# A change to a kernel

A Trainium2 kernel in raw Bass. Each change is traced through the code before it is run; then its result is given, and at the end why.

## The inputs

From the reference program:

~~~python
kernel_name = 'mk_gnn_resnorm_d1_gnn_r8_930787'
_drawn_inputs = setup_inputs
def setup_inputs(seed: int=0):
    np.random.seed(seed)
    _w = jnp.asarray
    def _rec_inputs():
        import jax
        import jax.numpy as jnp
        _gk = jax.random.key(seed)
        x = -0.0003713 + 1 * jax.random.normal(jax.random.fold_in(_gk, 1), (6250, 128), jnp.float32)
        _s = jax.random.randint(jax.random.fold_in(_gk, 2), (100000,), 0, 6250, jnp.int32)
        _d = jax.random.randint(jax.random.fold_in(_gk, 3), (100000,), 0, 6250, jnp.int32)
        _loop = jnp.arange(6250, dtype=jnp.int32)
        src = jnp.concatenate([_s, _d, _loop])
        dst = jnp.concatenate([_d, _s, _loop])
        _o = jnp.argsort(dst, stable=True)
        src = src[_o]
        dst = dst[_o]
        edge_attr_128 = 0.000189758 + 1.00013 * jax.random.normal(jax.random.fold_in(_gk, 11), (206250, 128), jnp.float32)
        return (x, src, dst, edge_attr_128)
    x, src, dst, edge_attr_128 = _rec_inputs()
    def _L0_gnn_setup():
        import jax, jax.numpy as jnp
        import numpy as np
        EPS = 1e-05
        key = jax.random.key(seed)
        ks = jax.random.split(key, 10)
        N, E, D = (12500, 50000, 128)
        H = 2 * D
        x = jax.random.normal(ks[0], (N, D), dtype=jnp.float32)
        edge_index = jax.random.randint(ks[1], (2, E), 0, N, dtype=jnp.int64)
        edge_attr = jax.random.normal(ks[2], (E, D), dtype=jnp.float32)
        s = 1.0 / np.sqrt(D)
        W1 = jax.random.uniform(ks[3], (D, H), jnp.float32, -s, s)
        b1 = jnp.zeros((H,), jnp.float32)
        W2 = jax.random.uniform(ks[4], (H, D), jnp.float32, -1.0 / np.sqrt(H), 1.0 / np.sqrt(H))
        b2 = jnp.zeros((D,), jnp.float32)
        ln_w = jnp.ones((D,), jnp.float32)
        ln_b = jnp.zeros((D,), jnp.float32)
        gn_w = jnp.ones((D,), jnp.float32)
        gn_b = jnp.zeros((D,), jnp.float32)
        gn_ms = jnp.ones((D,), jnp.float32)
        return {'x': x, 'edge_index': edge_index, 'edge_attr': edge_attr, 'W1': W1, 'b1': b1, 'W2': W2, 'b2': b2, 'ln_w': ln_w, 'ln_b': ln_b, 'gn_w': gn_w, 'gn_b': gn_b, 'gn_ms': gn_ms}
    _L0_gnn_all = _L0_gnn_setup()
    _L0_gnn_in = {k: v for k, v in _L0_gnn_all.items() if k in ('W1', 'b1', 'W2', 'b2', 'ln_w', 'ln_b', 'gn_w', 'gn_b', 'gn_ms')}
    del _L0_gnn_all
    return {'x': x, 'src': src, 'dst': dst, 'edge_attr_128': edge_attr_128, 'L0_gnn_W1': _L0_gnn_in['W1'], 'L0_gnn_b1': _L0_gnn_in['b1'], 'L0_gnn_W2': _L0_gnn_in['W2'], 'L0_gnn_b2': _L0_gnn_in['b2'], 'L0_gnn_ln_w': _L0_gnn_in['ln_w'], 'L0_gnn_ln_b': _L0_gnn_in['ln_b'], 'L0_gnn_gn_w': _L0_gnn_in['gn_w'], 'L0_gnn_gn_b': _L0_gnn_in['gn_b'], 'L0_gnn_gn_ms': _L0_gnn_in['gn_ms']}
def setup_inputs(seed=0):
    import zlib
    import numpy as np
    out = dict(_drawn_inputs(seed))
    spreads = {'L0_gnn_b1': (0.0, 0.8),
     'L0_gnn_b2': (0.0, 0.8),
     'L0_gnn_ln_w': (1.0, 0.6),
     'L0_gnn_ln_b': (0.0, 0.8),
     'L0_gnn_gn_w': (1.0, 0.2),
     'L0_gnn_gn_b': (0.0, 0.1),
     'L0_gnn_gn_ms': (1.0, 0.2)}
    factors = {}
    for name, (base, spread) in spreads.items():
        noise = np.random.default_rng([zlib.crc32(name.encode()), seed]).standard_normal(out[name].shape)
        drawn = base * np.exp(spread * noise) if base else spread * noise
        out[name] = jnp.asarray(drawn.astype(out[name].dtype))
    for name, factor in factors.items():
        out[name] = (out[name] * factor).astype(out[name].dtype)
    return out
~~~

## The kernel

This version passes the check below. Parts that the changes do not touch are left out, as marked.

~~~python
from contextlib import ExitStack
import concourse.bass as bass
from concourse import mybir
ALU = mybir.AluOpType
ACT = mybir.ActivationFunctionType
F32 = mybir.dt.float32
F32R = mybir.dt.float32r
BF16 = mybir.dt.bfloat16
I32 = mybir.dt.int32
I16 = mybir.dt.int16
AX_X = mybir.AxisListType.X
P = 128
EPS = 1e-5
TILES = 16
GROUP = P * TILES
WINDOW = 72
HALF = TILES // 2
# ... lines 18 to 23 stand in the diff
STRIDE = 16
CHUNK = 250
PAIRS = CHUNK // PAIR
BATCH = 25
BATCHES = PAIRS // BATCH
# ... lines 29 to 31 left out
BANKS = PAIRS // BANK
BPB = BATCH // BANK
CREDIT = BPB + 1
RING = 3
SHIFT = 7
DST_SHIFT = 13
# ... lines 38 to 44 stand in the diff
BLOCK = 4
def gnn_kernel(nc, x, src, dst, edge_attr, W1, b1, W2, b2, ln_w, ln_b, gn_w, gn_b, gn_ms, out):
    N, D = x.shape
    E = src.shape[0]
    H = W1.shape[1]
    HC = H // P
    FULL = E // GROUP
# ... lines 52 to 74 stand in the diff
    assert N <= 1 << DST_SHIFT and 0 < LISTED - E <= P and (ET * SPAN + P) // STRIDE < ROWS and STRIDE == 1 << 4
    listed = nc.dram_tensor("listed", (LISTED,), I32, kind="Internal").ap()
    listed_rows = nc.dram_tensor("listed_rows", (ROWS, P), I32, kind="Internal").ap()
    with ExitStack() as ctx:
        def sb(name, shape, dt=F32):
            return ctx.enter_context(nc.sbuf_tensor(name, shape, dt))
        def psum(name, shape, dt=F32):
            return ctx.enter_context(nc.psum_tensor(name, shape, dt))
        def sem(name):
            return ctx.enter_context(nc.semaphore(name))
        edges = sb("edges", [P, HALVES, HALF * D])
        onehot = sb("onehot", [P, PLACES, HALF * WINDOW])
        counts = sb("counts", [P, NT, CHUNK], F32R)
        x_hi = sb("x_hi", [P, NT, D], F32R)
        x_lo = sb("x_lo", [P, NT, D], F32R)
        LW = P * BP
        KW = KEYS * BP
        pool_m = sb("pool_m", [P, max(2 * NT * D, MARKED * (LW + KW))], BF16)
# ... lines 93 to 96 left out
        x_raw = pool_m[:, 0:2 * NT * D].bitcast(F32)
        xs = x_raw.rearrange("p (t d) -> p t d", d=D)
        behind = pool_m[:, 2 * NT * D:MARKED * (LW + KW)]
        below = behind[:, 0:BELOW * SEARCH * PAIRS].rearrange("p (s v) -> p s v", s=BELOW)
        behind_f = behind.bitcast(F32)
# ... lines 102 to 108 stand in the diff
        h = agg[:, 0:N]
        rows_f = agg[:, 0:GROUP]
# ... lines 111 to 120 stand in the diff
        par = sb("par", [P, 6])
        B2, LNW, LNB, GNW, GNB, GNM = range(6)
        iota_f = sb("iota_f", [P, P])
        prow_i = sb("prow_i", [P, 1], I32)
        prow_f = sb("prow_f", [P, 1])
        pair_i = sb("pair_i", [P, CHUNKS + 1], I32)
        pair_f = sb("pair_f", [P, CHUNKS + 1])
        pair_w = sb("pair_w", [P, CHUNKS + 1])
        tile_end_i = sb("tile_end_i", [P, SETS], I32)
        tile_end = sb("tile_end", [P, SETS])
        tile_f = sb("tile_f", [P, CHUNKS + 1])
        tile_rows = sb("tile_rows", [P, CHUNKS + 1, 2], I32)
        tile_slot = sb("tile_slot", [P, 2], I32)
# ... lines 134 to 156 left out
        wide = sb("wide", [P, 2])
        flag_i = sb("flag_i", [1, 1], I32)
        sums = sb("sums", [WINDOW, D])
        diag = junk[:, :].rearrange("p (k n) -> p k n", k=2)
        edge_dst, edge_src = lo_i[:, 0:TILES], hi_i[:, 0:TILES]
        edge_dst_f = junk[:, 0:TILES]
# ... lines 163 to 167 left out
        eps = [b[0:WINDOW, 0:D] for b in banks[3:6]]
        turned_sum = [b[:, D:D + WINDOW] for b in banks[3:6]]
        turn_ps, sps = banks[6], banks[7]
        KEY0, LO0 = 0, P
# ... lines 172 to 178 stand in the diff
        ends_loaded = sem("ends_loaded")
        src_loaded = sem("src_loaded")
        listed_ready = sem("listed_ready")
        listed_stored = sem("listed_stored")
        table_built = sem("table_built")
# ... lines 184 to 187 left out
        setup = sem("setup")
# ... lines 189 to 192 left out
        agg_zeroed = sem("agg_zeroed")
        pair_row_ready = sem("pair_row_ready")
        below_ready = sem("below_ready")
# ... lines 196 to 201 stand in the diff
        sums_turned = sem("sums_turned")
        edges_added = sem("edges_added")
        tile_staged = sem("tile_staged")
        row_staged = sem("row_staged")
        gathers_begun = sem("gathers_begun")
# ... lines 207 to 240 left out
        h_stats = sem("h_stats")
# ... lines 242 to 255 left out
        out_stored = sem("out_stored")
        HD = HALF * D
        edge_full = edge_attr[0:FULL * GROUP, :].rearrange("(g p j) d -> g p (j d)", p=P, j=TILES)
# ... lines 259 to 269 stand in the diff
                eng.dma_start(edges[0:REST_P, u0 + k, :], edge_rest[:, k * HD:(k + 1) * HD]).then_inc(loaded, 16)
                eng.dma_start(edges[REST_P:REST_P + 1, u0 + k, 0:more],
                              edge_last[:, k * HD:k * HD + more]).then_inc(loaded, 16)
        block = ctx.enter_context(nc.Block())
        @block.sync
        def _(sp):
            sp.wait_ge(rows_padded, 2)
            sp.dma_start(rows_i[0:FULL, :], dst_full).then_inc(dst_loaded, 16)
            sp.dma_start(rows_i[FULL:GROUPS, 0:REST], dst_rest).then_inc(dst_loaded, 16)
# ... lines 279 to 287 stand in the diff
            load_rest(sp, 2, tail_loaded)
            def general(n):
                sp.wait_ge(slots_clear, n + 1)
                sp.sem_inc(passes_begun, 1)
            def load_group(g, n):
                general(n)
                for k in range(2):
                    sp.dma_start(edges[:, k, :], edge_full[g, :, k * HD:(k + 1) * HD]).then_inc(group_loaded, 16)
                for to, a in ((edge_dst, dst), (edge_src, src)):
                    v = a[0:FULL * GROUP].rearrange("(g p j) -> g p j", p=P, j=TILES)
                    sp.dma_start(to[:, :], v[g, :, :]).then_inc(group_loaded, 16)
                for _ in range(4):
                    sp.sem_inc(group_loaded, 16)
            sp.wait_ge(mode_ready, 1)
            with sp.If(sp.value_load(flag_i[0:1, 0:1], min_val=0, max_val=1) > 0):
                with sp.Fori(0, PASSES) as w:
# ... lines 304 to 307 left out
                    for to, a in ((edge_dst, dst), (edge_src, src)):
                        whole = a[rest0:rest0 + REST_P * TILES].rearrange("(p j) -> p j", j=TILES)
                        more = a[rest0 + REST_P * TILES:E].rearrange("(a j) -> a j", a=1)
                        sp.dma_start(to[0:REST_P, :], whole).then_inc(group_loaded, 16)
                        sp.dma_start(to[REST_P:REST_P + 1, 0:REST_E], more).then_inc(group_loaded, 16)
            sp.wait_ge(agg_ready, 1)
            sp.dma_start(xs[:, 0:NT - 1, :], x[0:(NT - 1) * P, :].rearrange("(t p) d -> p t d", p=P)
                         ).then_inc(xs_loaded, 16)
            sp.dma_start(xs[0:LAST, NT - 1, :], x[(NT - 1) * P:N, :]).then_inc(xs_loaded, 16)
            out_blocks = out[0:BLOCKS * BLOCK * P, :].rearrange("(k t p) d -> k p t d", p=P, t=2 * BLOCK)
            with sp.Fori(0, BLOCKS // 2) as k:
                sp.wait_ge(out_ready, 2 * (BLOCK - ACT_TILES) * (k + 1))
                sp.wait_ge(act_out_ready, 2 * ACT_TILES * (k + 1))
                sp.dma_start(out_blocks[k, :, :, :], xs[:, bass.ds(k * (2 * BLOCK), 2 * BLOCK), :]
                             ).then_inc(out_stored, 16)
            sp.wait_ge(out_ready, NT - ACT_TILES * BLOCKS)
            sp.dma_start(out[(NT - 1) * P:N, :], xs[0:LAST, NT - 1, :]).then_inc(out_stored, 16)
            sp.wait_ge(out_stored, 16 * (BLOCKS // 2 + 1))
        @block.gpsimd
# ... lines 327 to 342 stand in the diff
            pool.memset(agg[:, :], 0.0).then_inc(agg_zeroed, 1)
# ... lines 344 to 362 stand in the diff
                    pool.wait_ge(group_loaded, (n + 1) * 128)
                    pool.sem_inc(gathers_begun, 1)
                    for j in range(TILES):
                        pool.indirect_dma_start(edges[:, 2 + j // HALF, (j % HALF) * D:(j % HALF + 1) * D], None, x,
                                                bass.IndirectOffsetOnAxis(edge_src[:, j:j + 1], 0)
                                                ).then_inc(group_gathered, 16)
        @block.scalar
# ... lines 370 to 380 stand in the diff
            act.dma_start(src_rows[FULL:GROUPS, 0:REST], src[FULL * GROUP:E].rearrange("(a e) -> a e", a=1)
                          ).then_inc(src_loaded, 16)
            act.wait_ge(rows_padded, 3)
            act.dma_start(x_raw[:, 0:(NT - 1) * D].rearrange("p (t d) -> p t d", d=D),
                          x[0:(NT - 1) * P, :].rearrange("(t p) d -> p t d", p=P)).then_inc(x_loaded, 16)
            act.dma_start(x_raw[0:LAST, (NT - 1) * D:NT * D], x[(NT - 1) * P:N, :]).then_inc(x_loaded, 16)
            act.dma_start(listed[E:LISTED].rearrange("(a e) -> a e", a=1), no_edges[:, 0:LISTED - E]
                          ).then_inc(listed_stored, 16)
            act.wait_ge(listed_ready, 1)
            act.dma_start(listed[0:FULL * GROUP].rearrange("(g e) -> g e", e=GROUP), src_rows[0:FULL, :]
                          ).then_inc(listed_stored, 16)
            act.dma_start(listed[FULL * GROUP:E].rearrange("(a e) -> a e", a=1), src_rows[FULL:GROUPS, 0:REST]
# ... lines 393 to 399 stand in the diff
                build_table(i)
            for k, a in enumerate((b2, ln_w, ln_b, gn_w, gn_b, gn_ms)):
# ... lines 402 to 404 left out
            for c in range(HC):
                act.dma_start(b1c[:, c:c + 1], column(b1[c * P:(c + 1) * P])).then_inc(weights_loaded, 16)
            act.wait_ge(x_loaded, 32)
            nc.scalar.copy(x_hi[:, :, :], x_raw.rearrange("p (t d) -> p t d", d=D)).then_inc(x_high, 1)
# ... lines 409 to 446 left out
            with act.Fori(0, CHUNKS) as c:
                copy_chunk(c)
            copy_sums(FULL - 1, 0)
            copy_sums(FULL, 1)
            act.wait_ge(mode_ready, 1)
            with act.If(act.value_load(flag_i[0:1, 0:1], min_val=0, max_val=1) > 0):
                with act.Fori(0, PASSES * GROUPS) as n:
                    act.wait_ge(group_summed, n + 1)
                    nc.scalar.copy(sums[:, :], eps[0]).then_inc(group_copied, 1)
            act.wait_ge(weights_loaded, 16 * (2 + HC))
            def relu(u, count):
                act.wait_ge(z_ready, count)
# ... lines 459 to 468 stand in the diff
            act.wait_ge(affine_ready, 1)
            def activate(k, u, free, width):
                if free is not None:
                    act.wait_ge(out_turned, free)
                nc.scalar.activation(gelu[:, u, 0:width], h[:, bass.ds(k * (BLOCK * P), width)],
                                     ACT.Gelu_apprx_tanh, scale=st[:, 10:11], bias=st[:, 12:13]
                                     ).then_inc(act_ready, 1)
            activate(0, 0, None, BLOCK * P)
            activate(1, 1, None, BLOCK * P)
            with act.Fori(1, BLOCKS // 2) as it:
                for u in range(2):
                    activate(it * 2 + u, u, it * 2 + (u - 1), BLOCK * P)
# ... lines 481 to 484 left out
            with act.Fori(0, BLOCKS // OPS) as k:
                for u in range(OPS):
                    for t in range(ACT_TILES):
                        at = bass.ds(k * (OPS * BLOCK) + (u * BLOCK + t), 1)
# ... lines 489 to 492 left out
        def _(pe):
            def search(steps):
                for i in steps:
                    pe.wait_ge(below_ready, i + 1)
                    for c in range(i % 2 * SEARCH, min(CHUNKS, (i % 2 + 1) * SEARCH)):
                        at = (c - i % 2 * SEARCH) * PAIRS
# ... lines 499 to 516 left out
            search(range(DST_AT + 3, 2 * SETS))
            def sum_tiles(u, s, k, tiles):
                oh = onehot[:, u % PLACES, :].rearrange("p (j w) -> p j w", w=WINDOW)
                for j in tiles:
                    last = nc.tensor.matmul(eps[s], oh[:, j, :], edges[:, u, j * D:(j + 1) * D],
                                            start=(k == 0 and j == 0), stop=(k == 1 and j == HALF - 1),
                                            skip_group_check=True)
                if tiles[-1] == HALF - 1:
                    last.then_inc(halves_free, 1)
            def begin_half(g, k, loaded, count):
                pe.wait_ge(onehot_ready, g * 2 + (k + 1))
# ... lines 528 to 533 stand in the diff
                                    ).then_inc(sums_turned, 1)
            def three_groups(r, first=False):
# ... lines 536 to 542 stand in the diff
            for r in range(LEAD0):
                three_groups(r, r == 0)
            with pe.Fori(LEAD0, LEAD - 2) as r:
                three_groups(r)
            def turn_keys(c):
                pe.wait_ge(keys_made, c + 1)
                for at, rows in ((LO0, lo_f), (KEY0, node_f)):
                    last = nc.tensor.transpose(turn_ps[:, at:at + PAIRS], rows[0:PAIRS, :], ident[0:PAIRS, 0:PAIRS])
                last.then_inc(keys_turned, 1)
            turn_keys(0)
            for r in range(LEAD - 2, LEAD):
                three_groups(r)
            def count_chunk(c):
                tiles = HPC * HALF // (BANKS - 1)
                for k in range(BANKS):
# ... lines 558 to 567 left out
                    last.then_inc(banks_done, 1)
                    for t in range((k - 2) * tiles, (k - (k < BANKS - 1)) * tiles, tiles) if k >= 2 else ():
# ... lines 570 to 576 stand in the diff
                    if k == KEYS_AT:
                        pe.wait_ge(keys_ready, c * 2 + 2)
# ... lines 579 to 581 left out
                for q in range(NT):
                    for part in (x_hi, x_lo):
                        last = nc.tensor.matmul(sps[:, 0:CHUNK], part[:, q, :], counts[:, q, :],
                                                start=(q == 0 and part is x_hi), stop=(q == NT - 1 and part is x_lo))
                last.then_inc(chunk_summed, 1)
            pe.wait_ge(x_split, NT // PIECE)
            with pe.Fori(0, CHUNKS) as c:
                count_chunk(c)
            pe.wait_ge(cover_in, 1)
            pe.wait_ge(keys_ready, 2 * (CHUNKS + 1))
# ... lines 592 to 601 left out
            with pe.If(pe.value_load(flag_i[0:1, 0:1], min_val=0, max_val=1) > 0):
                with pe.Fori(0, PASSES * GROUPS) as n:
                    pe.wait_ge(group_marked, n + 1)
                    pe.wait_ge(group_gathered, (n + 1) * (16 * TILES))
                    for i in range(4):
                        oh = onehot[:, i % 2, :].rearrange("p (j w) -> p j w", w=WINDOW)
# ... lines 608 to 615 left out
            pe.wait_ge(weights_loaded, 16 * (2 + HC))
            def up(c, u, free):
                if free is not None:
                    pe.wait_ge(hidden_ready, free)
                for k in range(HC):
                    last = nc.tensor.matmul(zps[u][:, k, 0:CHUNK], w1[:, k * P:(k + 1) * P],
                                            agg[:, bass.ds(c * CHUNK, CHUNK)], start=True, stop=True,
                                            skip_group_check=True)
                last.then_inc(z_ready, 1)
            def down(u, count, free):
                pe.wait_ge(hidden_ready, count)
                if free is not None:
                    pe.wait_ge(h_ready, free)
                for k in range(HC):
                    last = nc.tensor.matmul(hps[u][:, 0:CHUNK], w2[:, k, :], hidden[:, u, k, :],
                                            start=(k == 0), stop=(k == HC - 1))
                last.then_inc(h_summed, 1)
            up(0, 0, None)
            up(1, 1, None)
# ... lines 635 to 645 stand in the diff
                                 start=True, stop=True, skip_group_check=True).then_inc((mean_summed, root_in)[k], 1)
            def turn(u, count, free):
                pe.wait_ge(act_ready, count)
                if free is not None:
                    pe.wait_ge(y_ready, free)
                for t in range(BLOCK):
                    last = nc.tensor.transpose(ops[u][:, t * P:(t + 1) * P], gelu[:, u % 2, t * P:(t + 1) * P],
# ... lines 653 to 656 left out
            with pe.Fori(1, BLOCKS // OPS) as it:
# ... lines 658 to 661 left out
            nc.tensor.transpose(ops[0][0:LAST, 0:P], gelu[:, 0, 0:LAST], ident[:, :]).then_inc(out_turned, 1)
        @block.vector
        def _(dve):
            steps = [0]
            def link(ins, chain, count):
                count[0] += 1
                ins.then_inc(chain, 1)
                dve.wait_ge(chain, count[0])
            link(dve.memset(tile_end_i[:, :], 2 * N), setup, steps)
            dve.engine_nop().then_inc(rows_padded, 1)
            dve.memset(src_rows[96:P, REST:GROUP], 0)
            link(dve.memset(rows_i[96:P, REST:GROUP], -1), setup, steps)
            dve.engine_nop().then_inc(rows_padded, 1)
            dve.memset(no_edges[:, :], NO_EDGE)
            link(dve.memset(x_raw[96:P, (NT - 1) * D:NT * D], 0.0), setup, steps)
            dve.engine_nop().then_inc(rows_padded, 1)
# ... lines 678 to 686 left out
            dve.wait_ge(ends_loaded, 32)
# ... lines 688 to 702 left out
            link(dve.tensor_scalar(pad_f[0:GROUPS, :], rows_f[0:GROUPS, REST:GROUP], 0.0, PAD,
                                   ALU.is_lt, ALU.mult), setup, steps)
            link(dve.tensor_tensor(rows_f[0:GROUPS, REST:GROUP], rows_f[0:GROUPS, REST:GROUP],
                                   pad_f[0:GROUPS, :], ALU.add), setup, steps)
            dve.engine_nop().then_inc(rows_ready, 1)
            search(DST_AT + 1)
            link(dve.tensor_reduce(lo[0:GROUPS, :], rows_f[0:GROUPS, :], AX_X, ALU.min), setup, steps)
            assert steps[0] == ROWS_READ
            search(DST_AT + 2)
            link(dve.tensor_tensor(hi[:, :], hi[:, :], lo[:, :], ALU.subtract), setup, steps)
            dve.tensor_scalar(diag[:, 0, :], ident[:, :], lo[:, 0:1], None, ALU.mult)
            dve.tensor_scalar(diag[:, 1, :], ident[:, :], hi[:, 0:1], None, ALU.mult).then_inc(diag_ready, 1)
# ... lines 715 to 721 stand in the diff
            dve.tensor_copy(base_f[:, :], sps[:, 0:P])
            link(dve.tensor_reduce(wide[:, 0:1], sps[:, P:2 * P], AX_X, ALU.max), setup, steps)
            for q in range(TILES // 4):
                dve.wait_ge(turned, q + 1)
                dve.tensor_tensor(dst_cols[:, q * 4:q * 4 + 4, :],
                                  banks[q][:, :].rearrange("p (j g) -> p j g", g=P)[:, :, 0:GROUPS],
                                  base_f[:, 0:GROUPS].rearrange("p (a g) -> p a g", a=1).to_broadcast([P, 4, GROUPS]),
                                  ALU.subtract).then_inc(setup, 1)
# ... lines 730 to 739 stand in the diff
                return dve.value_load(base_i[0:1, bass.ds(g, 1)], min_val=0, max_val=N - 1)
            def add(g, s, base, chunks=None):
                dve.wait_ge(sums_turned, g + 4)
                dve.wait_ge(edges_added, g + 3)
                if chunks is not None:
                    dve.wait_ge(chunk_added, chunks)
                at = agg[:, bass.ds(base, WINDOW)]
# ... lines 747 to 756 stand in the diff
                at = bass.ds(i * PIECE, PIECE)
                dve.tensor_tensor(x_lo[:, at, :], xs[:, at, :], x_hi[:, at, :].bitcast(F32), ALU.subtract
                                  ).then_inc(x_split, 1)
            for i in range(DST_AT + 5, 2 * SETS):
                search(i)
                if i == DST_AT + 6:
                    dve.memset(tile_f[:, :], 0.0)
                    dve.memset(turned_lo[:, :, :], -1.0)
                    link(dve.memset(turned_key[:, :, :], -1.0), setup, steps)
# ... lines 766 to 772 stand in the diff
            dve.wait_ge(agg_zeroed, 1)
            three_groups(1)
            dve.wait_ge(x_high, 1)
            split_x(0)
# ... lines 777 to 780 left out
            def stage_tile(c):
                dve.tensor_copy(tile_slot[0:PAIRS, :], tile_rows[0:PAIRS, bass.ds(c, 1), :].rearrange(
# ... lines 783 to 792 left out
            def make_keys(c):
# ... lines 794 to 796 left out
                dve.tensor_scalar(lo_i[0:PAIRS, :], w, P - 1, None, ALU.bitwise_and).then_inc(prep, 1)
# ... lines 798 to 802 left out
                dve.scalar_tensor_tensor(junk[0:PAIRS, 0:P], node_f[0:PAIRS, :], -1.0, node_f[0:PAIRS, :],
                                         ALU.add, ALU.mult).then_inc(prep, 1)
                dve.tensor_copy(lo_f[0:PAIRS, :], lo_i[0:PAIRS, :]).then_inc(prep, 1)
                prep_chain(dve.scalar_tensor_tensor(node_f[0:PAIRS, :], node_f[0:PAIRS, :], float(NT), hi_i[0:PAIRS, :],
                                                    ALU.mult, ALU.add), n + 7)
                dve.tensor_scalar(junk[0:PAIRS, 0:P], junk[0:PAIRS, 0:P], 0.0, 0.0, ALU.is_equal, ALU.add,
                                  accum_out=covered[0:PAIRS, bass.ds(c, 1)]).then_inc(keys_made, 1)
                dve.wait_ge(keys_made, c + 1)
            def mark_batch(c, b):
# ... lines 812 to 817 left out
                for rows, to, n in ((turned_lo, mark_lo, P), (turned_key, mark_key, KEYS)):
                    last = dve.tensor_tensor(to[b % MARKED], values[:, 0:n, :],
# ... lines 820 to 835 stand in the diff
            def head(c, chunks):
                g = c * GPC + LEAD * GPC
# ... lines 838 to 870 stand in the diff
            with dve.Fori(1, CHUNKS) as c:
                head(c, c)
                rest(c, c - 1, c * GPC + (LEAD * GPC - 2))
            steps = [0]
            def step(ins):
                link(ins, norm, steps)
            dve.memset(st[:, 21:22], EPS)
            step(dve.memset(st[:, 20:21], 0.0))
            step(dve.tensor_reduce(st[0:PAIRS, 20:21], covered[0:PAIRS, :], AX_X, ALU.add))
# ... lines 880 to 889 stand in the diff
            dve.engine_nop().then_inc(mode_ready, 1)
# ... lines 891 to 897 stand in the diff
                dve.memset(agg[:, :], 0.0).then_inc(agg_clear, 1)
                dve.memset(pass_base[:, :], -float(WINDOW)).then_inc(agg_clear, 1)
                dve.wait_ge(agg_clear, 2)
                with dve.Fori(0, PASSES) as w:
                    dve.tensor_scalar(pass_base[:, :], pass_base[:, :], float(WINDOW), None, ALU.add
                                      ).then_inc(agg_clear, 1)
                    dve.wait_ge(agg_clear, w + 3)
                    dve.sem_inc(passes_begun, 1)
                    with dve.Fori(0, GROUPS) as g:
                        n = w * GROUPS + g
# ... lines 908 to 913 left out
                        for k in range(2):
                            oh = onehot[:, k, :].rearrange("p (j w) -> p j w", w=WINDOW)
                            near_k = edge_dst_f[:, k * HALF:(k + 1) * HALF].rearrange("p (j a) -> p j a", a=1)
                            last = dve.tensor_tensor(oh, window, near_k.to_broadcast([P, HALF, WINDOW]), ALU.is_equal)
                        last.then_inc(group_marked, 1)
                        dve.wait_ge(group_turned, n + 1)
                        at = agg[:, bass.ds(w * WINDOW, WINDOW)]
                        dve.tensor_tensor(at, at, turned_sum[0], ALU.add).then_inc(group_added, 1)
                        dve.wait_ge(group_added, n + 1)
            dve.engine_nop().then_inc(agg_ready, 1)
            dve.wait_ge(params_loaded, 16 * 6)
            def keep(c, u, count):
                hc = h[:, bass.ds(c * CHUNK, CHUNK)]
                dve.wait_ge(h_summed, count)
# ... lines 928 to 938 stand in the diff
            step(dve.bn_aggr(mv[:, :], stats[:, :, :].rearrange("p c s -> p (c s)")))
            dve.tensor_scalar(c(0), m, 1.0 / D, None, ALU.mult).then_inc(mean_in, 1)
            dve.wait_ge(mean_summed, 1)
            step(dve.tensor_tensor(c(2), m, turn_ps[:, 0:1], ALU.subtract))
            step(dve.tensor_tensor(c(3), c(2), c(2), ALU.mult))
            step(dve.tensor_tensor(c(3), c(3), v, ALU.add))
            dve.tensor_scalar(c(1), c(3), 1.0 / D, None, ALU.mult).then_inc(mean_in, 1)
            dve.wait_ge(root_out, 1)
            step(dve.reciprocal(c(4), c(4)))
            step(dve.tensor_tensor(c(5), c(4), par[:, LNW:LNW + 1], ALU.mult))
            step(dve.tensor_scalar(c(6), c(2), c(5), par[:, LNB:LNB + 1], ALU.mult, ALU.add))
            step(dve.tensor_tensor(c(7), c(6), par[:, GNM:GNM + 1], ALU.mult))
# ... lines 951 to 953 left out
            dve.scalar_tensor_tensor(c(9), v, c(9), c(8), ALU.mult, ALU.add).then_inc(root_in, 1)
# ... lines 955 to 962 left out
            dve.engine_nop().then_inc(affine_ready, 1)
            dve.wait_ge(xs_loaded, 32)
            def finish(t0, u, count, tiles, rows):
# ... lines 966 to 968 left out
                dve.scalar_tensor_tensor(y, y, 2.0, got, ALU.mult, ALU.add).then_inc(y_ready, 1)
# ... lines 970 to 975 left out
            dve.memset(lnstats[:, NT - 1, :], 1.0).then_inc(ln, 1)
# ... lines 977 to 985 left out
            dve.wait_ge(ln_stats, NT)
            steps = [1]
# ... lines 988 to 997 left out
            dve.tensor_tensor(rstd[:, :], rstd[:, :], lngap[:, :], ALU.add).then_inc(root_in, 1)
# ... lines 999 to 1005 left out
            dve.engine_nop().then_inc(scales_ready, 1)
# ... lines 1007 to 1032 left out
~~~

## The check

Each version is built for the chip and then run in the instruction-level simulator with its race detector on. The run must end, and the outputs must be finite and agree with the reference within bounds. A version can fail by a data race, a semaphore race, a deadlock, NaN or inf, wrong values, a read of memory that it has not written, or a refusal by the build. The simulator fills memory that was never written with NaN and refuses most reads of bytes that still belong to an earlier tile.

## Change 1, to the kernel above

~~~diff
--- before.py
+++ after.py
@@ -18,6 +18,8 @@
 HALVES = 6
 PLACES = 3
 GPC = 3
+GATHERED = 33
+FIRST = 8
 HPC = 2 * GPC
 PAD = 1.0e6
 PAIR = 2
@@ -38,7 +40,7 @@
 NO_EDGE = (1 << 30) - 1
 KEYS_AT = 20
 BELOW = 3
-SEARCH = 13
+SEARCH = 9
 PIECE = 7
 OPS = 4
 ACT_TILES = 2
@@ -52,23 +54,27 @@
     REST = E - FULL * GROUP
     REST_P, REST_E = REST // TILES, REST % TILES
     GROUPS = FULL + 1
-    CHUNKS = N // CHUNK
+    ALL = N // CHUNK
+    CHUNKS = ALL - FIRST
+    BEGIN = GATHERED * GROUP
     LEAD = (FULL // GPC) - CHUNKS
     LEAD0 = 2
     assert D == P and REST and REST_E > HALF and GROUPS <= P and FULL == (LEAD + CHUNKS) * GPC + 1
-    assert CHUNKS * CHUNK == N and CHUNKS % 2 == 1 and LEAD > LEAD0 + 3
+    assert ALL * CHUNK == N and ALL % 2 == 1 and GATHERED == LEAD + CHUNKS and LEAD > 11
     PASSES = -(-N // WINDOW)
     NT = -(-N // P)
     LAST = N - (NT - 1) * P
     BLOCKS = (NT - 1) // BLOCK
-    assert PIECE * (LEAD - 1) == NT
+    assert NT % PIECE == 0 and BEGIN % (2 * P) == 0 and BEGIN % STRIDE == 0 and GATHERED == 33
     assert BLOCKS * BLOCK == NT - 1 and BLOCKS % 2 == 0
     KEYS = PAIR * NT
     SPAN = 2 * P
     ET = E // SPAN
-    SETS = -(-ET // P)
-    NPAIR = N // PAIR
+    ET0 = BEGIN // SPAN
+    SETS = -(-(ET - ET0) // P)
+    NPAIR = CHUNKS * PAIRS
     ROWS = E // STRIDE + 1
+    ROW0 = BEGIN // STRIDE
     AT_ONCE = 3
     PARTS = LEAD0 * GPC + AT_ONCE
     LISTED = (ROWS - 1) * STRIDE + P
@@ -102,7 +108,7 @@
         lnstats = behind_f[:, 0:6 * NT].rearrange("p (t s) -> p t s", s=6)
         lnmean, lngap, rstd = [behind_f[:, k * NT:(k + 1) * NT] for k in (6, 7, 8)]
         lnmean_act = behind_f[:, 9 * NT:10 * NT]
-        stats = behind_f[:, 10 * NT:10 * NT + 6 * CHUNKS].rearrange("p (c s) -> p c s", s=6)
+        stats = behind_f[:, 10 * NT:10 * NT + 6 * ALL].rearrange("p (c s) -> p c s", s=6)
         values = sb("values", [P, P, BP], BF16)
         pair_row = values[:, :, :].rearrange("p v n -> p (v n)")[:, 0:NPAIR + 7].bitcast(I16)
         agg = sb("agg", [P, N + WINDOW])
@@ -111,10 +117,11 @@
         rows_i = agg[:, GROUP:2 * GROUP].bitcast(I32)
         src_rows = agg[:, 2 * GROUP:3 * GROUP].bitcast(I32)
         pad_f = onehot[:, :, :].rearrange("p s e -> p (s e)")[:, 0:GROUP - REST]
+        src_cols = sb("src_cols", [P, 2, HALF], I32)
         dst_cols = sb("dst_cols", [P, TILES, GROUPS], BF16)
         hidden = onehot[:, :, :].rearrange("p s e -> p (s e)")[:, 0:2 * HC * CHUNK].rearrange(
             "p (u k n) -> p u k n", u=2, k=HC)
-        gelu = behind_f[:, 10 * NT + 6 * CHUNKS:10 * NT + 6 * CHUNKS + 2 * BLOCK * P].rearrange("p (u n) -> p u n", u=2)
+        gelu = behind_f[:, 10 * NT + 6 * ALL:10 * NT + 6 * ALL + 2 * BLOCK * P].rearrange("p (u n) -> p u n", u=2)
         w1 = sb("w1", [P, H])
         w2 = sb("w2", [P, HC, D])
         b1c = sb("b1c", [P, HC])
@@ -172,7 +179,7 @@
         zps = [banks[u][:, :].rearrange("p (k n) -> p k n", k=HC) for u in range(2)]
         hps = [banks[2], banks[3]]
         ops = [banks[4], sps, banks[0], banks[1]]
-        DST_AT = 5
+        DST_AT = 3
         ROWS_READ = 10
         rows_padded = sem("rows_padded")
         dst_loaded = sem("dst_loaded")
@@ -196,6 +203,7 @@
         below_used = sem("below_used")
         edge_loaded = [sem(f"edge_loaded{i}") for i in range(HALVES)]
         tail_loaded = sem("tail_loaded")
+        rows_gathered = [sem(f"rows_gathered{k}") for k in range(2)]
         onehot_ready = sem("onehot_ready")
         halves_free = sem("halves_free")
         sums_copied = sem("sums_copied")
@@ -259,11 +267,14 @@
         rest0 = FULL * GROUP
         edge_rest = edge_attr[rest0:rest0 + REST_P * TILES, :].rearrange("(p j) d -> p (j d)", j=TILES)
         edge_last = edge_attr[rest0 + REST_P * TILES:E, :].rearrange("(a j) d -> a (j d)", a=1)
+        src_groups = src[0:FULL * GROUP].rearrange("(g p j) -> g p j", p=P, j=TILES)
         dst_full = dst[0:FULL * GROUP].rearrange("(g e) -> g e", e=GROUP)
         dst_rest = dst[FULL * GROUP:E].rearrange("(a e) -> a e", a=1)
         dst_tiles = dst[0:ET * SPAN].rearrange("(t e) -> t e", e=SPAN)
         def column(a):
             return a.rearrange("(p a) -> p a", a=1)
+        def group_of(r, j):
+            return r if j == GPC - 1 else r * (GPC - 1) + (GATHERED + j)
         def load_rest(eng, u0, loaded):
             for k in range(2):
                 more = min(HALF, REST_E - k * HALF) * D
@@ -279,9 +290,12 @@
             def load(g, k, u, free):
                 sp.wait_ge(halves_free, free)
                 sp.dma_start(edges[:, u, :], edge_full[g, :, k * HD:(k + 1) * HD]).then_inc(edge_loaded[u], 16)
+                if u // 2 == GPC - 1:
+                    sp.dma_start(src_cols[:, k, :], src_groups[g, :, k * HALF:(k + 1) * HALF]
+                                 ).then_inc(edge_loaded[u], 16)
             with sp.Fori(0, LEAD + CHUNKS) as r:
                 for u in range(HPC):
-                    load(r * GPC + u // 2, u % 2, u, r * HPC + (u + 1))
+                    load(group_of(r, u // 2), u % 2, u, r * HPC + (u + 1))
             for k in range(2):
                 load(FULL - 1, k, k, 2 * (FULL - 1) + k + 1)
             sp.wait_ge(halves_free, 2 * FULL + 2)
@@ -327,16 +341,24 @@
         def _(pool):
             pool.iota(iota_i[:, :], [[1, P]], base=0, channel_multiplier=0)
             pool.iota(prow_i[:, :], [[0, 1]], base=0, channel_multiplier=1)
-            pool.iota(pair_i[:, :], [[PAIR * PAIRS, CHUNKS + 1]], base=0, channel_multiplier=PAIR)
+            pool.iota(pair_i[:, :], [[PAIR * PAIRS, CHUNKS + 1]], base=FIRST * CHUNK, channel_multiplier=PAIR)
             pool.memset(ones_b[:, :], 1.0)
             pool.memset(ones[:, :], 1.0).then_inc(consts_ready, 1)
             half = SEARCH * PAIRS
             for at, to in ((0, half), (half, NPAIR + 7)):
-                pool.iota(pair_row[:, at:to], [[1, to - at]], base=at, channel_multiplier=0,
+                pool.iota(pair_row[:, at:to], [[1, to - at]], base=FIRST * PAIRS + at, channel_multiplier=0,
                           allow_small_or_imprecise_dtypes=True).then_inc(pair_row_ready, 1)
             for s, places in ((halves_free, HALVES), (sums_copied, 3), (sums_turned, 3), (edges_added, 3),
                               (banks_done, CREDIT), (chunk_summed, 1), (chunk_added, 1)):
                 pool.sem_inc(s, places)
+            def gather_half(r, k):
+                pool.wait_ge(edge_loaded[HPC - 2 + k], r * 32 + 32)
+                for j in range(HALF):
+                    pool.indirect_dma_start(edges[:, HPC - 2 + k, j * D:(j + 1) * D], None, x,
+                                            bass.IndirectOffsetOnAxis(src_cols[:, k, j:j + 1], 0),
+                                            compute_op=ALU.add).then_inc(rows_gathered[k], 16)
+            for k in range(2):
+                gather_half(0, k)
             pool.wait_ge(setup, ROWS_READ)
             pool.wait_ge(turned, TILES // 4)
             pool.wait_ge(listed_stored, 48)
@@ -344,19 +366,37 @@
             pool.wait_ge(below_ready, 2 * SETS)
             pool.iota(values[:, :, :], [[1, P], [0, BP]], base=0, channel_multiplier=0,
                       allow_small_or_imprecise_dtypes=True).then_inc(pads_ready, 1)
-            with pool.Fori(0, CHUNKS + 1) as c:
-                pool.wait_ge(table_built, 16 * PARTS)
+            def gather_begins(c):
                 pool.wait_ge(tile_staged, c + 1)
                 pool.sem_inc(gathers_begun, 1)
                 for k in range(2):
                     pool.indirect_dma_start(begins[0:PAIRS, k * P:(k + 1) * P], None, listed_rows,
                                             bass.IndirectOffsetOnAxis(tile_slot[0:PAIRS, k:k + 1], 0)
                                             ).then_inc(begins_loaded, 16)
+            def gather_near(c):
                 pool.wait_ge(row_staged, c + 1)
                 pool.sem_inc(gathers_begun, 1)
                 pool.indirect_dma_start(near[0:PAIRS, :], None, listed_rows,
                                         bass.IndirectOffsetOnAxis(row_slot[0:PAIRS, 0:1], 0)
                                         ).then_inc(near_loaded, 16)
+            for k in range(2):
+                gather_half(1, k)
+            with pool.Fori(2, LEAD - 3) as r:
+                for k in range(2):
+                    gather_half(r, k)
+            pool.wait_ge(table_built, 16 * PARTS)
+            gather_begins(0)
+            for k in range(2):
+                gather_half(LEAD - 3, k)
+            gather_near(0)
+            for r in range(LEAD - 2, LEAD):
+                for k in range(2):
+                    gather_half(r, k)
+            with pool.Fori(0, CHUNKS) as c:
+                gather_begins(c + 1)
+                gather_half(c + LEAD, 0)
+                gather_near(c + 1)
+                gather_half(c + LEAD, 1)
             pool.wait_ge(mode_ready, 1)
             with pool.If(pool.value_load(flag_i[0:1, 0:1], min_val=0, max_val=1) > 0):
                 with pool.Fori(0, PASSES * GROUPS) as n:
@@ -370,11 +410,12 @@
         def _(act):
             act.wait_ge(rows_padded, 1)
             whole = (SETS - 1) * P
+            ends = dst_tiles[ET0:ET, :]
             with nc.allow_non_contiguous_dma("a word of each tile"):
                 act.dma_start(tile_end_i[:, 0:SETS - 1],
-                              dst_tiles[0:whole, SPAN - 1].rearrange("(s p) -> p s", p=P)).then_inc(ends_loaded, 16)
-                act.dma_start(tile_end_i[0:ET - whole, SETS - 1:SETS],
-                              dst_tiles[whole:ET, SPAN - 1:SPAN]).then_inc(ends_loaded, 16)
+                              ends[0:whole, SPAN - 1].rearrange("(s p) -> p s", p=P)).then_inc(ends_loaded, 16)
+                act.dma_start(tile_end_i[0:ET - ET0 - whole, SETS - 1:SETS],
+                              ends[whole:ET - ET0, SPAN - 1:SPAN]).then_inc(ends_loaded, 16)
             act.wait_ge(rows_padded, 2)
             act.dma_start(src_rows[0:FULL, :], src[0:FULL * GROUP].rearrange("(g e) -> g e", e=GROUP)
                           ).then_inc(src_loaded, 16)
@@ -393,7 +434,7 @@
                           ).then_inc(listed_stored, 16)
             act.wait_ge(listed_stored, 48)
             def build_table(i):
-                at, to = (ROWS * k // PARTS for k in (i, i + 1))
+                at, to = (ROW0 + (ROWS - ROW0) * k // PARTS for k in (i, i + 1))
                 act.dma_start(listed_rows[at:to, :], bass.AP(listed.tensor, at * STRIDE, [[STRIDE, to - at], [1, P]])
                               ).then_inc(table_built, 16)
             for i in range(AT_ONCE):
@@ -459,10 +500,10 @@
                 for c in range(HC):
                     nc.scalar.activation(hidden[:, u, c, :], zps[u][:, c, 0:CHUNK], ACT.Relu,
                                          bias=b1c[:, c:c + 1]).then_inc(hidden_ready, 1)
-            with act.Fori(0, CHUNKS // 2) as it:
+            with act.Fori(0, ALL // 2) as it:
                 for u in range(2):
                     relu(u, it * 2 + (u + 1))
-            relu(0, CHUNKS)
+            relu(0, ALL)
             for k, (a, b) in enumerate(((st[:, 4:5], turn_ps[:, 1:2]), (st[:, 9:10], st[:, 9:10]))):
                 act.wait_ge(root_in, k + 1)
                 nc.scalar.activation(a, b, ACT.Sqrt, bias=st[:, 21:22]).then_inc(root_out, 1)
@@ -528,6 +569,11 @@
                 if k == 0:
                     pe.wait_ge(edges_added, g + 1)
                 pe.wait_ge(loaded, count)
+            def begin_of(g, r, u):
+                if u // 2 == GPC - 1:
+                    begin_half(g, u % 2, rows_gathered[u % 2], r * (16 * HALF) + 16 * HALF)
+                else:
+                    begin_half(g, u % 2, edge_loaded[u], r * 16 + 16)
             def turn_sums(g, s):
                 pe.wait_ge(sums_copied, g + 4)
                 nc.tensor.transpose(turned_sum[s], sums[:, :], ident[0:WINDOW, 0:WINDOW]
@@ -536,7 +582,7 @@
                 for j in range(GPC):
                     for k in range(2):
                         u = 2 * j + k
-                        begin_half(r * GPC + j, k, edge_loaded[u], r * 16 + 16)
+                        begin_of(r * GPC + j, r, u)
                         sum_tiles(u, j, k, range(HALF))
                     if not (first and j == 0):
                         turn_sums(r * GPC + (j - 1), (j - 1) % 3)
@@ -570,7 +616,7 @@
                         u = t // HALF
                         g = c * GPC + (LEAD * GPC + u // 2)
                         if t % HALF == 0:
-                            begin_half(g, u % 2, edge_loaded[u], (c + LEAD) * 16 + 16)
+                            begin_of(g, c + LEAD, u)
                         sum_tiles(u, u // 2, u % 2, range(t % HALF, t % HALF + tiles))
                         if (t + tiles) % (2 * HALF) == 0:
                             turn_sums(g - 1, (u // 2 - 1) % 3)
@@ -635,11 +681,11 @@
             down(0, HC, None)
             up(2, 0, HC)
             down(1, 2 * HC, None)
-            with pe.Fori(0, (CHUNKS - 3) // 2) as it:
+            with pe.Fori(0, (ALL - 3) // 2) as it:
                 for u in range(2):
                     up(it * 2 + (u + 3), 1 - u, it * (2 * HC) + (u + 2) * HC)
                     down(u, it * (2 * HC) + (u + 3) * HC, it * 2 + (u + 1))
-            down(0, CHUNKS * HC, CHUNKS - 2)
+            down(0, ALL * HC, ALL - 2)
             for k in range(2):
                 pe.wait_ge(mean_in, k + 1)
                 nc.tensor.matmul(turn_ps[:, k:k + 1], ones[:, :], st[:, k:k + 1],
@@ -715,7 +761,12 @@
             search(DST_AT + 3)
             dve.wait_ge(src_loaded, 32)
             dve.scalar_tensor_tensor(src_rows[0:GROUPS, :], rows_i[0:GROUPS, :], DST_SHIFT, src_rows[0:GROUPS, :],
-                                     ALU.logical_shift_left, ALU.bitwise_or).then_inc(listed_ready, 1)
+                                     ALU.logical_shift_left, ALU.bitwise_or).then_inc(setup, 1)
+            steps[0] += 1
+            dve.wait_ge(setup, steps[0])
+            dve.memset(src_rows[0:GATHERED - 1, :], 0)
+            link(dve.memset(src_rows[GATHERED - 1:GATHERED, :], 0), setup, steps)
+            dve.engine_nop().then_inc(listed_ready, 1)
             search(DST_AT + 4)
             dve.wait_ge(base_summed, 1)
             dve.tensor_copy(base_i[:, :], sps[0:1, 0:P])
@@ -730,10 +781,11 @@
             steps[0] += TILES // 4
             dve.wait_ge(setup, steps[0])
             window = iota_f[:, 0:WINDOW].rearrange("p (a w) -> p a w", a=1).to_broadcast([P, HALF, WINDOW])
-            def mark(g, k, j):
+            def mark(g, k, j, of=None):
+                of = g if of is None else of
                 dve.wait_ge(halves_free, g * 2 + (k + HALVES + 1 - PLACES))
                 oh = onehot[:, (2 * j + k) % PLACES, :].rearrange("p (j w) -> p j w", w=WINDOW)
-                dve.tensor_tensor(oh, window, dst_cols[:, k * HALF:(k + 1) * HALF, bass.ds(g, 1)
+                dve.tensor_tensor(oh, window, dst_cols[:, k * HALF:(k + 1) * HALF, bass.ds(of, 1)
                                                        ].to_broadcast([P, HALF, WINDOW]),
                                   ALU.is_equal).then_inc(onehot_ready, 1)
             def base_of(g):
@@ -747,10 +799,10 @@
                 dve.tensor_tensor(at, at, turned_sum[s], ALU.add).then_inc(edges_added, 1)
             def three_groups(r, first=False, batches=0):
                 for j in range(GPC):
-                    mark(r * GPC + j, 0, j)
+                    mark(r * GPC + j, 0, j, group_of(r, j))
                     if not first:
-                        add(r * GPC + (j - GPC), j, base_of(r * GPC + (j - GPC)))
-                    mark(r * GPC + j, 1, j)
+                        add(r * GPC + (j - GPC), j, base_of(group_of(r - 1, j)))
+                    mark(r * GPC + j, 1, j, group_of(r, j))
                     if GPC - 1 - batches <= j < GPC - 1:
                         mark_batch(0, j - (GPC - 1 - batches))
             def split_x(i):
@@ -766,7 +818,8 @@
                     dve.engine_nop().then_inc(pads_ready, 1)
             three_groups(0, True)
             dve.wait_ge(below_used, 2 * SETS)
-            link(dve.tensor_copy(tile_f[0:PAIRS, 0:CHUNKS], turn_ps[0:PAIRS, 0:CHUNKS]), setup, steps)
+            link(dve.tensor_scalar(tile_f[0:PAIRS, 0:CHUNKS], turn_ps[0:PAIRS, 0:CHUNKS], float(ET0), None, ALU.add),
+                 setup, steps)
             for k in range(2):
                 link(dve.tensor_scalar(tile_rows[:, :, k], tile_f[:, :], float(SPAN // STRIDE),
                                        float(k * P // STRIDE), ALU.mult, ALU.add), setup, steps)
@@ -820,16 +873,15 @@
                                              rows[:, b:b + 1, :].to_broadcast([P, n, BP]), ALU.is_equal)
                 last.then_inc(marks_ready, 1)
             stage_tile(0)
-            with dve.Fori(2, LEAD - 3) as r:
+            with dve.Fori(2, NT // PIECE + 1) as r:
                 three_groups(r)
                 split_x(r - 1)
+            with dve.Fori(NT // PIECE + 1, LEAD - 3) as r:
+                three_groups(r)
             stage_row(0)
             three_groups(LEAD - 3)
-            split_x(LEAD - 4)
-            split_x(LEAD - 3)
             make_keys(0)
             three_groups(LEAD - 2)
-            split_x(LEAD - 2)
             dve.wait_ge(x_split, NT // PIECE)
             dve.wait_ge(pads_ready, 2)
             three_groups(LEAD - 1, batches=2)
@@ -838,33 +890,35 @@
                 stage_tile(c + 1)
                 if chunks is not None:
                     mark_batch(c, 0)
-                mark(g, 0, 0)
-                base = base_of(g - GPC)
+                r = c + LEAD
+                mark(g, 0, 0, group_of(r, 0))
+                base = base_of(group_of(r - 1, 0))
                 if chunks is not None:
                     mark_batch(c, 1)
                 add(g - GPC, 0, base, chunks)
-                mark(g, 1, 0)
+                mark(g, 1, 0, group_of(r, 0))
                 mark_batch(c, 2)
-                mark(g + 1, 0, 1)
+                mark(g + 1, 0, 1, group_of(r, 1))
             def rest(c, before, groups):
                 g = c * GPC + LEAD * GPC
-                base = base_of(g + (1 - GPC))
+                r = c + LEAD
+                base = base_of(group_of(r - 1, 1))
                 if before is not None:
                     add_chunk(before, groups)
                 stage_row(c + 1)
                 add(g + (1 - GPC), 1, base, c + 1)
                 mark_batch(c, 3)
-                mark(g + 1, 1, 1)
-                base = base_of(g + (2 - GPC))
+                mark(g + 1, 1, 1, group_of(r, 1))
+                base = base_of(group_of(r - 1, 2))
                 mark_batch(c, 4)
                 add(g + (2 - GPC), 2, base)
-                mark(g + 2, 0, 2)
+                mark(g + 2, 0, 2, group_of(r, 2))
                 make_keys(c + 1)
-                mark(g + 2, 1, 2)
+                mark(g + 2, 1, 2, group_of(r, 2))
             def add_chunk(c, groups):
                 dve.wait_ge(chunk_summed, c + 2)
                 dve.wait_ge(edges_added, groups + 3)
-                at = agg[:, bass.ds(c * CHUNK, CHUNK)]
+                at = agg[:, bass.ds(c * CHUNK + FIRST * CHUNK, CHUNK)]
                 dve.tensor_tensor(at, at, sps[:, 0:CHUNK], ALU.add).then_inc(chunk_added, 1)
             head(0, None)
             rest(0, None, None)
@@ -880,10 +934,10 @@
             dve.engine_nop().then_inc(cover_in, 1)
             for g in (FULL - 1, FULL):
                 mark(g, 0, g % GPC)
-                add(g - 3, (g - 3) % 3, base_of(g - 3), CHUNKS)
+                add(g - 3, (g - 3) % 3, base_of(group_of(LEAD + CHUNKS - 1, g - FULL + 1)), CHUNKS)
                 mark(g, 1, g % GPC)
             dve.wait_ge(cover_summed, 1)
-            step(dve.tensor_scalar(wide[:, 1:2], turn_ps[:, 0:1], float(E), None, ALU.not_equal))
+            step(dve.tensor_scalar(wide[:, 1:2], turn_ps[:, 0:1], float(E - BEGIN), None, ALU.not_equal))
             step(dve.tensor_scalar(wide[:, 0:1], wide[:, 0:1], float(WINDOW), None, ALU.is_ge))
             step(dve.tensor_tensor(wide[:, 0:1], wide[:, 0:1], wide[:, 1:2], ALU.max))
             step(dve.tensor_copy(flag_i[:, :], wide[0:1, 0:1]))
@@ -891,7 +945,8 @@
             flag = dve.value_load(flag_i[0:1, 0:1], min_val=0, max_val=1)
             add_chunk(CHUNKS - 1, FULL - 2)
             dve.wait_ge(chunk_added, CHUNKS + 1)
-            for g in range(FULL - 2, GROUPS):
+            add(FULL - 2, (FULL - 2) % 3, base_of(group_of(LEAD + CHUNKS - 1, GPC - 1)))
+            for g in (FULL - 1, FULL):
                 add(g, g % 3, base_of(g))
             dve.wait_ge(edges_added, GROUPS + 3)
             with dve.If(flag > 0):
@@ -928,11 +983,11 @@
                 dve.tensor_scalar(hc, hps[u][:, 0:CHUNK], par[:, B2:B2 + 1], None, ALU.add).then_inc(h_ready, 1)
                 dve.wait_ge(h_ready, count)
                 dve.bn_stats(stats[:, bass.ds(c, 1), :].rearrange("p a s -> p (a s)"), hc).then_inc(h_stats, 1)
-            with dve.Fori(0, CHUNKS // 2) as it:
+            with dve.Fori(0, ALL // 2) as it:
                 for u in range(2):
                     keep(it * 2 + u, u, it * 2 + (u + 1))
-            keep(CHUNKS - 1, 0, CHUNKS)
-            dve.wait_ge(h_stats, CHUNKS)
+            keep(ALL - 1, 0, ALL)
+            dve.wait_ge(h_stats, ALL)
             def c(k):
                 return st[:, k:k + 1]
             m, v = mv[:, 0:1], mv[:, 1:2]
~~~

### Trace

1. Hunks in order.
- Constants: `GATHERED = 33`, `FIRST = 8`, `SEARCH` 13 to 9.
- `ALL`, `CHUNKS = ALL - FIRST`, `BEGIN`, `ET0`, `SETS`, `NPAIR`, `ROW0`, new asserts.
- `stats` is sized by `ALL` and `gelu` starts behind it; new SBUF tensor `src_cols` [128, 2, 8] int32.
- `DST_AT` 5 to 3; new semaphores `rows_gathered[0..1]`; `src_groups`, `group_of`.
- SP `load`: a second DMA into `src_cols` on `edge_loaded[4]`, `edge_loaded[5]`.
- Pool: shifted iota bases; `gather_half` accumulates rows of `x` into `edges[:, 4+k]`; the gather loop is re-cut.
- ACT: `ends` from `ET0`, table from `ROW0`, relu loop over `ALL`.
- PE: `begin_of`; MLP loops over `ALL`.
- DVE: packing increments `setup`, two memsets on `src_rows`, `mark(..., of)`, `tile_f + ET0`, `split_x` schedule, `add_chunk` offset, cover `E - BEGIN`, tail adds, `keep` over `ALL`.

2. Numbers. E = 206250, FULL = 100, REST = 1450, GROUPS = 101, ALL = 25, CHUNKS = 17, LEAD = 33 - 17 = 16, BEGIN = 67584, NT = 49, ET = 805, ET0 = 264, SETS = ceil(541/128) = 5, NPAIR = 2125, ROWS = 12891, ROW0 = 4224. Asserts: 100 == 33·3 + 1; 33 == 16 + 17; 49 % 7 == 0; 67584 = 264·256 = 4224·16. All hold.

3. Do the search steps fit 2·SETS = 10? DVE uses DST_AT+1..+4 = 4..7, then `range(8, 10)`; `i == DST_AT + 6` = 9 lies inside, so the `tile_f` and `turned_*` memsets still run. Even steps cover chunks 0..8, odd steps 9..16. `half` = 1125 and 2125 - 1125 = 1000 fits a 1125 slot. `ends`: whole = 512, remainder 541 - 512 = 29 rows; the other rows keep the `2 * N` memset. The search body (lines 678 to 702) and the count behind `ROWS_READ` are left out.

4. `group_of`: r = 0 gives 33, 34, 0; r = 16 gives 65, 66, 16; r = 32 gives 97, 98, 32. Groups 0..98 appear once each, and 99, 100 stay in the tail. Tail adds: g = 99 adds running index 96 with `group_of(32, 0)` = 97; g = 100 adds 97 with group 98; `add(FULL - 2, ...)` uses group 32. Marks and bases agree.

5. `edge_loaded[4+k]`: two DMAs per round, 32 per round; Pool waits `r * 32 + 32`. Can round r+1 fill round r's count? `load` for round r+1 waits `halves_free >= (r+1)*6 + u + 1`; less the credit of 6, that is PE's increment for half u of round r. PE issues that only after `rows_gathered[k] >= r*128 + 128`, which follows Pool's wait. So only 0..32 above r·32 is reachable, and the same chain keeps `src_cols[:, k]` from being rewritten under the eight gathers. The `src_cols` slice has 8 contiguous int32 in its last dim.

6. `rows_gathered[k]`: 8 DMAs × 16 = 128 per round, waited in full. Round r+1's gathers sit behind `edge_loaded`, behind PE's use of round r. The accumulate is issued from GpSimd, which the Trainium skill's "DMA: Bandwidth & Descriptors" names as the only engine for it. The eight destinations are disjoint column blocks, and the plain load into them has fully landed at the Pool wait. Nothing else touches those bytes until PE's wait.

7. Can Pool's order lock up? After round 1 Pool gathers rounds 2..12, then waits `table_built` and `tile_staged >= 1`. DVE's `stage_tile(0)` precedes its round 2. `gather_near(0)` follows round 13's gathers, whose loads need PE round 12; DVE marks round 12 before `stage_row(0)`, which needs only `gather_begins(0)`, already issued. `make_keys(0)` follows DVE round 13, whose adds need round 12 and whose marks need PE halves already gathered. In the chunk loop, `gather_begins(c+1)` follows `stage_tile(c + 1)` at the top of `head`; `gather_near(c+1)` follows `stage_row(c + 1)` in `rest`, ahead of `mark(g + 2, ...)`. Half 1 of round c+16 is gathered before PE needs it. No cycle appears in the printed lines; the waits of lines 783 to 802 are left out.

8. `split_x`: `split_x(0)`, then r = 2..7 gives pieces 1..6, seven in all, matching `x_split >= NT // PIECE` = 7. The removed calls carried no waits. The second loop runs r = 8..12.

9. The added DVE lines. `memset(src_rows[0:GATHERED - 1, :], 0)` covers partitions 0..31 and starts at 0. `memset(src_rows[GATHERED - 1:GATHERED, :], 0)` covers partition 32 alone, starting on a quadrant edge. Both follow `dve.wait_ge(setup, steps[0])` on the packing instruction, so the write-after-write is ordered. The two memsets are disjoint, and `link` plus the `engine_nop` on the in-order DVE queue precede ACT's `wait_ge(listed_ready, 1)`, the idiom of the `rows_padded` lines with a completion wait on the last write. Operands are legal.

10. Does the extra `setup` increment disturb Pool's `wait_ge(setup, ROWS_READ)`? The value 10 is reached at the `tensor_reduce`, earlier than the new increments, each by 1 and each waited on at once. `agg` is zeroed after `listed_stored >= 48`, which follows the memsets. That closes.

11. What does the zero mean? A zeroed word reads as dst 0, src 0. In `make_keys` the key is node·49 + hi with node relative to the pair; the first counted pair is node 2000, so dst 0 gives a negative node, outside {0, 1}, neither counted nor covered. Only table rows from ROW0 are read, and row 4224 starts at edge 67584, so zeroed entries are not even in the table.

12. Is every edge from 67584 on counted? Chunks cover dst ≥ 2000. In-degree averages 33, so edge 67584 has dst near 2048; the spread of the cumulative count at node 2000 is about 200 against a margin near 1580. All such edges have dst ≥ 2000, so cover = E - BEGIN = 138666. Pairs 2000..~2048 count zero tiles, giving tile 264, rows 4224 and 4232, both built by part 0: `at` = ROW0. Does the fine search go below ROW0? `stage_row` is left out; a count added to the tile row cannot be negative. Those pairs see edges of higher dst, which cover nothing. A pair straddling edge 67584 starts at row 4224 or near it and sees only its later edges, the earlier ones having come through the gather. The last staging column (c = 17) holds `tile_f` = 0, so rows 0 and 8 of `listed_rows` are gathered; rows below 4224 are no longer written by `build_table`.

13. Follow that. `memset(tile_f[:, :], 0.0)` sets all 18 columns; the add of `ET0` covers only `0:CHUNKS`. `tile_rows[:, 17, k]` = 0·16 + 8k = 0, 8. At c = 16 `head` calls `stage_tile(17)` and Pool runs `gather_begins(17)`, reading `listed_rows` rows 0 and 8 through `tile_slot`. Before the change part 0 began at row 0; now `at, to = (ROW0 + ...)` starts at 4224. `listed_rows` is an Internal DRAM tensor with no other printed writer. The read meets never-written memory on every schedule, and `gather_near(17)` then indexes from that content.

14. Weighing. Build, semaphores and ordering of the new gathers close in steps 5 to 10. The fault of step 13 is certain: an indirect read of `listed_rows` rows 0 and 8 that nothing wrote, in the last chunk trip. The words are int32, so they may pass as garbage that matches no pair, leaving the output right; how the simulator treats such a DRAM read the Trainium skill does not say. The check lists a read of unwritten memory as a failure, so that is the forecast.

Verdict before the run: it reads memory that it has not written, or goes out of bounds (chance of passing: 35 in 100).

### Result

The version read memory that it had not written, or went out of bounds.

~~~text
RuntimeError: Attempt to read data for DRAM tensor listed_rows accessed memory that's uninitialized
~~~

## Trying a fix

Step 13 already found this: the uninitialized `listed_rows` in the message is rows 0 and 8, staged from column 17 of `tile_f`, which keeps 0 while the table starts at `ROW0` = 4224. That unused column needs the base tile `ET0` as its filler.

~~~diff
--- before.py
+++ after.py
@@ -813,5 +813,5 @@
                 search(i)
                 if i == DST_AT + 6:
-                    dve.memset(tile_f[:, :], 0.0)
+                    dve.memset(tile_f[:, :], float(ET0))
                     dve.memset(turned_lo[:, :, :], -1.0)
                     link(dve.memset(turned_key[:, :, :], -1.0), setup, steps)
~~~

Column 17 now gives rows 264·16 = 4224 and 4232, both built before the `table_built` wait is met; columns 0..16 are still overwritten by the counts plus `ET0`. The following near gather should start only a few rows higher. Nodes of column 17 begin at 6250, so the edges read there give negative relative nodes and cover nothing. No count or space changes. A second fault in the new accumulating gathers or the left-out waits remains possible. Chance of passing: 82 in 100.

The patched version passed the check.

The run confirms that column 17 was the fault and that no other one fails this check; on a chip the patched version was not run. The patch cures the read and gives up no overlap and no part of the change. The cause's "unused column" serves no node, but `gather_begins(17)` does read through it. Where the near gather starts and the negative relative nodes rest on left-out lines. Starting `build_table` at row 0 again should also mend the read, with a longer table; that was not run.

## Why change 1 failed

The deciding rule comes from the message: a read of integer words that nothing wrote in an Internal DRAM tensor like `listed_rows` is refused, even where no node depends on the words. Before the change `ROWS * k // PARTS` began the table at row 0, so the filler 0 of the memset named rows that Pool's wait on `table_built` had covered. Harm on a chip is not settled: how the stale words would shape `row_slot` depends on `stage_row`, which is not printed.

The trace in hindsight. Steps 12 and 13 decided it, by the real cause, and the forecast of the failure was right. One statement is false: step 11's "Only table rows from ROW0 are read"; rows 0 and 8 are read at c = 16, as steps 12 and 13 then found. The result settles step 14's doubt: the simulator refuses the int32 DRAM read. Steps 3, 7 and 12 flagged left-out lines; step 11's pair-relative node, step 12's "cannot be negative" and step 13's remark on `gather_near(17)` rested on unprinted code.

To carry over. When a change builds only the upper part of a table, recompute every index that can reach an indirect gather from that table, including filler values left by a memset in a look-ahead column (`c + 1` on the last trip) that the new offset does not cover.
